# A change to a kernel

A Trainium2 kernel in raw Bass. Each change is traced through the code before it is run; then its result is given, and at the end why.

## The inputs

From the reference program:

~~~python
kernel_name = 'mk_audio_tower_d1_tok_audfeat512_r4_c40982'
~~~

The reference program's inputs, by name, type and shape:

~~~text
x: float32 [64, 125, 128]
L0_tok_Wf: float32 [128, 128]
L0_tok_bf: float32 [128]
L0_tok_Wi: float32 [128, 128]
L0_tok_bi: float32 [128]
L0_tok_Wh: float32 [128, 128]
L0_tok_bh: float32 [128]
L0_attn_W_slow: float32 [2576, 128]
L0_attn_W_out: float32 [128, 512]
L0_attn_ln_gamma: float32 [128]
L0_attn_ln_beta: float32 [128]
L0_ffn_weight: float32 [128, 128]
~~~

## The kernel

This version passes the check below. Parts that the changes do not touch are left out, as marked.

~~~python
import concourse.bass as bass
from concourse import mybir
from contextlib import ExitStack
F32 = mybir.dt.float32
BF16 = mybir.dt.bfloat16
U32 = mybir.dt.uint32
ALU = mybir.AluOpType
ACT = mybir.ActivationFunctionType
AX = mybir.AxisListType
N = 64
T = 125
TT = T + 1
TP = 128
C = 128
H, D = 8, 64
HD = H * D
PR = 5 * D + 2
NT = TP // 2
NS = NT // 2
# ... lines 20 to 26 stand in the diff
    def __call__(self, ins):
        ins.then_inc(self.sem, 1)
        self.n += 1
    def wait_for(self, n):
        self.eng.wait_ge(self.sem, self.start + n)
    def wait(self):
        self.wait_for(self.n)
    def link(self, ins):
        self(ins)
        self.wait()
# ... lines 37 to 45 stand in the diff
        def keep(name, shape, dt=F32):
            return ctx.enter_context(nc.sbuf_tensor(name, shape, dt))
        ident = keep("ident", [128, 128])
# ... lines 49 to 60 left out
        def sb(name, shape, dt=F32):
            return c.enter_context(nc.sbuf_tensor(name, shape, dt))
# ... lines 63 to 71 left out
def weights(nc, v, wsT, gates, biases, gam, bet, hT, mask):
    ident, identb, ones, consts, woT, wq, wmax = (v[k] for k in "ident identb ones consts woT wq wmax".split())
    W_slow, W_out = v["W_slow"], v["W_out"]
    with ExitStack() as c:
        def sb(name, shape, dt=F32):
            return c.enter_context(nc.sbuf_tensor(name, shape, dt))
        def sem(name):
            return c.enter_context(nc.semaphore(name))
        maskP = sb("maskP", [128, 128])
        rows = sb("rows", [128, 5, 4, C])
        brows = sb("brows", [2 * H, C])
        worows = sb("worows", [C, HD])
# ... lines 84 to 86 left out
        banks = [c.enter_context(nc.psum_tensor(f"turn{k}", [128, 512], F32)) for k in range(8)]
        loaded, consts_set, turned, copied, chain = (sem(s) for s in (
            "loaded", "consts_set", "turned", "copied", "w8_step"))
# ... lines 90 to 96 stand in the diff
                for par in range(2):
                    sp.dma_start(rows[D * par:D * par + D, kind, :, :],
                                 per_head[par::2, kind * D:(kind + 1) * D, :].rearrange("h d c -> d h c")
# ... lines 100 to 106 stand in the diff
            for k, name in enumerate(("bf", "bi", "bh")):
                sp.dma_start(biases[:, k:k + 1], v[name].rearrange("(p a) -> p a", a=1)).then_inc(loaded, 16)
            sp.dma_start(gam[:, :], v["gamma"].rearrange("(p a) -> p a", a=1)).then_inc(loaded, 16)
            sp.dma_start(bet[:, :], v["beta"].rearrange("(p a) -> p a", a=1)).then_inc(loaded, 16)
        @block.gpsimd
        def _(pool):
# ... lines 113 to 144 left out
        def _(act):
            act.preload_act_table_set("natural_log_exp_and_others")
            act.wait_ge(turned, 1)
            for kind in range(5):
                act.activation(wsT[:, kind * HD:(kind + 1) * HD], banks[kind][:, :], ACT.Copy)
            act.activation(wsT[:, 5 * HD:], banks[5][:, 0:2 * H], ACT.Copy)
            act.activation(woT[:, :, :].rearrange("p a b -> p (a b)"), banks[6][:, :], ACT.Copy).then_inc(copied, 1)
            act.wait_ge(copied, 1)
# ... lines 153 to 180 left out
def mingru(nc, v, gates, biases, hT):
    ident, one, bhh = v["ident"], v["one"], v["bhh"]
    G = 4
    NG = N // G
    W = G * T
# ... lines 186 to 189 left out
        def sb(name, shape, dt=F32):
            return c.enter_context(nc.sbuf_tensor(name, shape, dt))
        def sem(name):
            return c.enter_context(nc.semaphore(name))
        def pb(name):
            return c.enter_context(nc.psum_tensor(name, [128, 512], F32))
# ... lines 196 to 200 left out
        zr = [sb(f"zr{b}", [C, 2, W]) for b in range(2)]
        ex = [sb(f"ex{b}", [C, 2, W]) for b in range(2)]
# ... lines 203 to 215 left out
        x_turned, x_copied, z_made, act_step, dve_step, pool_step, edge, s_apart = (sem(s) for s in (
            "x_turned", "x_copied", "z_made", "gru_act", "gru_dve", "gru_pool", "edges", "waited"))
        AS, DS, PS = 5, 13, 6
        block = c.enter_context(nc.Block())
        @block.sync
        def _(sp):
            with sp.Fori(0, NG // 2) as i:
                for b in range(2):
                    sp.wait_ge(x_turned, i * 2 + 1)
                    apart(sp, s_apart)
                    sp.dma_start(xin[b][:, :, :], v["x"][bass.ds(i * (2 * G) + b * G, G), :, :]
                                 .rearrange("g t c -> t g c")).then_inc(x_in[b], 16)
# ... lines 228 to 249 left out
            def turn(g, b):
                act.wait_ge(x_turned, g + 2)
                if not isinstance(g, int) or g > 0:
                    act.wait_ge(z_made, g)
                act.activation(xT[b][:, :], px[b][:, 0:W], ACT.Copy).then_inc(x_copied, 1)
# ... lines 255 to 345 left out
        self.t, self.full, self.free = tensor, full, free
        self.uses = [(u.split("-")[0], int((u.split("-") + [0])[1])) for u in uses.split()]
    def before(self, i):
        if isinstance(i, int):
            return sum(min(max(i - lag, 0), NS) for _, lag in self.uses)
        return i * len(self.uses) - sum(lag for _, lag in self.uses)
# ... lines 352 to 356 left out
    def wait_emptied(self, eng, i, use):
        eng.wait_ge(self.free, self.index(i, use) + 2)
# ... lines 359 to 368 left out
def attention_setup(nc, v, wsT, gam, bet, hT, mask):
    ident, one, eps = v["ident"], v["one"], v["eps"]
    k_scr, y_scr, z_scr = v["k_scr"], v["y_scr"], v["z_scr"]
    B = 32
    U = 2 * 2 * H
    with ExitStack() as c:
        def sb(name, shape, dt=F32):
            return c.enter_context(nc.sbuf_tensor(name, shape, dt))
        def sem(name):
            return c.enter_context(nc.semaphore(name))
# ... lines 379 to 381 left out
        pair = range(2)
# ... lines 383 to 389 left out
        r_stored = [sem(f"r_stored{g}") for g in pair]
# ... lines 391 to 393 left out
        nmax = sb("nmax", [128, 3 * H])
        ek = [[sb(f"ek{g}{k}", [128, H, D]) for k in range(3)] for g in pair]
# ... lines 396 to 402 stand in the diff
        prod = sb("prod", [128, 2, B * B // 4])
        xid = sb("xid", [128, B, B])
# ... lines 405 to 407 left out
        yf = [sb(f"yf{g}", [128, 2 * H, D]) for g in pair]
        zf = [sb(f"zf{g}", [128, H, D]) for g in pair]
# ... lines 410 to 416 left out
        b4 = bank(4, "z0-2 r0 r1 Tr0 Tr1 ca0-1")
# ... lines 418 to 420 left out
        bn, bz = (b7, b0), (b4, b6)
        by, bc = ((b2, b3), (b5, b1)), ((b4, b5), (b2, b3))
        (s_hcol, s_var1, s_rstd1, s_var2, s_rstd2, s_yn, s_blog, s_bsum, s_sbeta, s_e, s_cc, s_kt, s_xT, s_xact,
         s_xpool, s_xi, s_apart, s_zeroed, s_dve, s_act) = (sem(s) for s in (
            "hcol_ready var1_ready rstd1_ready var2_ready rstd2_ready yn_ready beta_log beta_softplus sbeta_ready e_ready "
            "scales_ready kt_ready xT_ready xexp_act xexp_pool xi_reset waited zeroed dve_step act_step").split())
        k_stored = [sem(f"k_stored{g}") for g in pair]
# ... lines 428 to 433 stand in the diff
                ins = pe.matmul(out[rows, :], lhsT[rows, :], rhs_[rows, :], start=True, stop=True)
            return ins
        @block.sync
# ... lines 437 to 449 stand in the diff
                    for g in pair:
                        sp.dma_start(rows_of(v["res_scr"], i, g), res[g][:, :]).then_inc(r_stored[g], 16)
                if live[2]:
# ... lines 453 to 470 stand in the diff
                      *r_stored, s_kt, s_xact, s_xpool, s_xT):
                pe.sem_inc(s, 1)
            pe.wait_ge(s_zeroed, 7)
            def step(i, par, live):
                if live[0]:
                    pe.wait_ge(s_hcol, i + 1)
                    b0.wait_free(pe, i, "ph")
# ... lines 478 to 525 left out
                if live[0]:
                    for g in pair:
# ... lines 528 to 537 left out
                        for par_h, b in enumerate((b5, b6)):
                            b.wait_free(pe, i, f"A{g}")
                            apart(pe, s_apart)
                            rows = slice(D * par_h, D * par_h + D)
                            for kind in pair:
# ... lines 543 to 549 stand in the diff
                    b2.wait_emptied(pe, i, "Tq1")
                    for par_h, b in enumerate((b7, b1)):
                        b.wait_free(pe, i, "P")
                        apart(pe, s_apart)
                        rows = slice(D * par_h, D * par_h + D)
                        for g in pair:
                            for hp in range(4):
                                for a in pair:
                                    own = slice(N * a, N * a + N)
# ... lines 559 to 584 left out
        def _(act):
# ... lines 586 to 588 left out
            def step(i, par, live):
                chain = Tally(act, s_act, i * PER)
                if live[0]:
                    for g in pair:
                        ins = act.activation(hcol[g][:, :].rearrange("c (a n) -> c a n", a=2),
                                             hT[:, :, bass.ds(i * 4 + 2 * g, 2)].rearrange("c n a -> c a n"), ACT.Copy)
                    ins.then_inc(s_hcol, 1)
                if live[2]:
                    for g in pair:
# ... lines 598 to 606 stand in the diff
                    for g in pair:
                        act.wait_ge(var, i * 2 + g + 1)
# ... lines 609 to 612 left out
                def keep_y(g):
                    for kind, (b, use) in enumerate(zip(by[g], ("ya", "yb"))):
                        b.wait_full(act, i, f"{use}{g}")
                        act.activation(yi[g][:, kind * H:(kind + 1) * H, :].rearrange("p h d -> p (h d)"),
                                       b.t[:, :], ACT.Copy).then_inc(b.free, 1)
                if live[0]:
                    rsqrt(0, s_var1, s_rstd1)
# ... lines 620 to 628 stand in the diff
                    keep_y(0)
                if live[0]:
                    for g in pair:
                        bn[g].wait_full(act, i, f"pn{g}")
                        act.activation(nT[g][:, :], bn[g].t[:, 0:128], ACT.Identity, scale=gam[:, :], bias=bet[:, :]
                                       ).then_inc(bn[g].free, 1)
                if live[1]:
                    keep_y(1)
                if live[0]:
                    for g in pair:
# ... lines 639 to 641 left out
                        for k, b, use in ((1, b3, "k"), (2, b4, "r"), (0, b2, "q")):
                            b.wait_emptied(act, i, f"{use}{g}")
                            act.activation(ek[g][k][:, :, :], ek[g][k][:, :, :], ACT.Exp).then_inc(s_e, 1)
                            if k == 1:
                                act.wait_ge(s_bsum, i * 2 + g + 1)
                                act.activation(sbeta[g][:, :], sbeta[g][:, :], ACT.Exp, scale=-0.5
                                               ).then_inc(s_sbeta, 1)
                if live[0]:
# ... lines 650 to 657 stand in the diff
                            linv = lin[:, :, :].rearrange("p x (g k v) -> p g v k x", g=2, v=2)
                            cv = cexp[par][g][:, :, :].rearrange("p (k v) x -> p v k x", v=2)
                            for blk in range(4):
                                rows = slice(B * blk, B * blk + B)
                                act.activation(linv[rows, g, par_h, :, :],
                                               units[rows, :, B * (blk % 2):B * (blk % 2) + B], ACT.Copy)
                            for a in pair:
                                rows = slice(N * a, N * a + B)
# ... lines 666 to 670 left out
        def _(dve):
            MASK, SUBTRACT = (4, 5), (10, 15)
            dve.wait_ge(s_zeroed, 7)
            CB = B // 4
# ... lines 675 to 780 left out
        def _(pool):
# ... lines 782 to 789 left out
            def step(i, par, live):
# ... lines 791 to 793 left out
                if live[0]:
                    for g in pair:
                        pool.wait_ge(s_blog, i * 2 + g + 1)
# ... lines 797 to 803 stand in the diff
                                               ).then_inc(s_kt, 1)
                    pool.wait_ge(s_xT, i + 1)
                    apart(pool, s_apart)
# ... lines 807 to 1001 stand in the diff
    NTT = TT // 2
    with ExitStack() as c:
        def sb(name, shape, dt=F32):
            return c.enter_context(nc.sbuf_tensor(name, shape, dt))
        def sem(name):
            return c.enter_context(nc.semaphore(name))
        LB = 3
        assert NTT % LB == 0
        trio = range(LB)
        rows = [sb(f"hrows{b}", [128, HD]) for b in trio]
# ... lines 1012 to 1027 left out
        s_in = [sem(f"rows_in{b}") for b in trio]
        s_out = [sem(f"stored{b}") for b in trio]
        s_apart, s_t, s_hT, s_o, s_h2, s_var, s_rstd, s_act, s_dve, s_ln, s_a, s_b = (sem(s) for s in (
            "waited rows_turned hsT_ready product_ready h2_ready fvar_ready frstd_ready fact_step fdve_step ln_ready "
            "amax_turned amax_spread").split())
        with nc.Block() as block:
            @block.sync
            def _(sp):
                sp.dma_start(res[:, :, :], v["res_scr"][0:TT, :, :].rearrange("(j a) n c -> (a n) j c", a=2)
                             ).then_inc(s_res, 16)
                with sp.Fori(0, NTT // LB) as i:
# ... lines 1039 to 1053 stand in the diff
                                               ident[:, :])
                        ins.then_inc(s_t, 1)
# ... lines 1056 to 1062 left out
            def _(act):
                act.preload_act_table_set("natural_log_exp_and_others")
                with act.Fori(0, NTT // LB) as i:
                    for b in trio:
                        act.wait_ge(s_t, i * LB + b + 1 + 1)
                        act.wait_ge(s_o, i * LB + 1)
                        act.activation(hT[b][:, :, :].rearrange("p a b -> p (a b)"), pt[b][:, :], ACT.Copy
                                       ).then_inc(s_hT, 1)
                    act.wait_ge(s_var, i * LB + LB)
                    act.activation(lnv[:, :], mv[:, :, 1], ACT.Ln, bias=eps).then_inc(s_act, 1)
                    act.wait_ge(s_act, i + 1)
                    act.activation(rstd[:, :], lnv[:, :], ACT.Exp, scale=-0.5).then_inc(s_rstd, 1)
# ... lines 1075 to 1103 left out
        s_qt, s_qT, s_p, s_f, s_e, s_c = (sem(s) for s in (
            "q_turned qT_ready linear_ready fin_ready e_step chain_step").split())
# ... lines 1106 to 1124 left out
            def _(act):
                act.preload_act_table_set("natural_log_exp_and_others")
                with act.Fori(0, NTT // LB) as i:
                    for b in trio:
                        act.wait_ge(s_qt, i * LB + b + 1)
                        act.wait_ge(s_p, i * LB + 1)
                        act.activation(qT[b][:, :], pt[b][:, 0:64].bitcast(BF16), ACT.Copy).then_inc(s_qT, 1)
# ... lines 1132 to 1156 left out
            def _(sp):
                with sp.Fori(0, NTT // LB) as i:
                    for b in trio:
                        sp.wait_ge(s_f, i * LB + b + 1 + 1)
                        apart(sp, s_apart)
                        for a in range(2):
                            sp.dma_start(out[:, bass.ds(i * (2 * LB) + 2 * b + a, 1), :].rearrange("n a c -> (a n) c"),
                                         fin[b][N * a:N * a + N, :]).then_inc(s_out[b], 16)
                for b in trio:
                    sp.wait_ge(s_out[b], 32 * (NTT // LB) + 1)
# ... lines 1167 to 1181 left out
~~~

## The check

Each version is built for the chip and then run in the instruction-level simulator with its race detector on. The run must end, and the outputs must be finite and agree with the reference within bounds. A version can fail by a data race, a semaphore race, a deadlock, NaN or inf, wrong values, a read of memory that it has not written, or a refusal by the build. The simulator fills memory that was never written with NaN and refuses most reads of bytes that still belong to an earlier tile.

## Change 1, to the kernel above

~~~diff
--- before.py
+++ after.py
@@ -20,7 +20,6 @@
 EPS = 1e-5
 CUT = 40.0
 FP8_MAX = 448.0
-HP = 4
 class Tally:
     def __init__(self, eng, sem, start=0):
         self.eng, self.sem, self.n, self.start = eng, sem, 0, start
@@ -37,9 +36,9 @@
 def apart(eng, sem):
     eng.sem_inc(sem, 1)
 def audio_layer(nc, x, Wf, bf, Wi, bi, Wh, bh, W_slow, W_out, gamma, beta, weight, out):
-    k_scr = nc.dram_tensor("k_scr", (TP, N, HD), F32, kind="Internal").ap()
-    y_scr = nc.dram_tensor("y_scr", (TP, N, HD), F32, kind="Internal").ap()
-    z_scr = nc.dram_tensor("z_scr", (TP, N, HD), F32, kind="Internal").ap()
+    k_scr = nc.dram_tensor("k_scr", (128, TP, 4, N), F32, kind="Internal").ap()
+    y_scr = nc.dram_tensor("y_scr", (N, TP, HD), F32, kind="Internal").ap()
+    z_scr = nc.dram_tensor("z_scr", (N, TP, HD), F32, kind="Internal").ap()
     res_scr = nc.dram_tensor("res_scr", (TP, N, C), F32, kind="Internal").ap()
     ctx = ExitStack()
     with ctx:
@@ -90,7 +89,7 @@
         amax_t, amax_b = sem("amax_turned"), sem("amax_spread")
         per_head = W_slow.rearrange("(h r) c -> h r c", r=PR)
         block = c.enter_context(nc.Block())
-        NLOAD = 10 + 2 + 1 + 1 + 3 + 3 + 2
+        NLOAD = 10 + 2 + 2 + 1 + 3 + 3 + 2
         @block.sync
         def _(sp):
             for kind in range(5):
@@ -100,7 +99,9 @@
                                  ).then_inc(loaded, 16)
             for r in range(2):
                 sp.dma_start(brows[H * r:H * r + H, :], per_head[:, 5 * D + r, :]).then_inc(loaded, 16)
-            sp.dma_start(worows[:, :], W_out).then_inc(loaded, 16)
+            for b in range(2):
+                sp.dma_start(worows[:, 256 * b:256 * b + 256].rearrange("c (q i) -> c q i", q=4),
+                             W_out.rearrange("c (q b i) -> c b q i", q=4, b=2)[:, b, :, :]).then_inc(loaded, 16)
             sp.dma_start(w8[:, :], v["weight"]).then_inc(loaded, 16)
             for k, name in enumerate(("Wf", "Wi", "Wh")):
                 sp.dma_start(gates[:, k, :], v[name]).then_inc(loaded, 16)
@@ -396,7 +397,8 @@
         sums = [sb(f"sums{g}", [128, 3 * H]) for g in pair]
         cc = [sb(f"cc{g}", [128, 3 * H]) for g in pair]
         kt = [[sb(f"kt{g}{k}", [128, H, D]) for k in range(3)] for g in pair]
-        kT = [[sb(f"kT{g}{k}", [128, 4, 128]) for k in range(3)] for g in pair]
+        kT = [[sb(f"kT{g}{k}", [128, 4, 128]) for k in range(2)] for g in pair]
+        rT = [sb(f"rT{g}", [128, 2, 4, N]) for g in pair]
         lin = sb("lin", [128, B, U])
         lt = sb("lt", [128, B, B])
         xi = sb("xi", [128, B, B])
@@ -428,6 +430,10 @@
         y_stored = [sem(f"y_stored{g}") for g in pair]
         z_stored = [sem(f"z_stored{g}") for g in pair]
         block = c.enter_context(nc.Block())
+        def by_parity(rows):
+            return rows.rearrange("p (b q) d -> p q b d", b=2)
+        def by_pair(b):
+            return b[:, :].rearrange("p (q b d) -> p q b d", q=4, b=2)
         def per_tau(pe, out, lhsT, rhs_):
             for a in pair:
                 rows = slice(N * a, N * a + N)
@@ -437,13 +443,16 @@
         def _(sp):
             def rows_of(scr, i, g):
                 return scr[bass.ds(i * 4 + 2 * g, 2), :, :].rearrange("a n c -> (a n) c")
+            def store(scr, i, g, src, done):
+                for a in pair:
+                    sp.dma_start(scr[:, bass.ds(i * 4 + 2 * g + a, 1), :].rearrange("n a c -> (n a) c"),
+                                 src[N * a:N * a + N, :, :].rearrange("p h d -> p (h d)")).then_inc(done, 16)
             def step(i, par, live):
                 if live[2]:
                     for g in pair:
                         b7.wait_emptied(sp, i, f"fb{g}")
                         apart(sp, s_apart)
-                        sp.dma_start(rows_of(y_scr, i - 2, g), yf[g][:, H:, :].rearrange("p h d -> p (h d)")
-                                     ).then_inc(y_stored[g], 16)
+                        store(y_scr, i - 2, g, yf[g][:, H:, :], y_stored[g])
                 if live[0]:
                     b0.wait_emptied(sp, i, "ph")
                     apart(sp, s_apart)
@@ -453,18 +462,17 @@
                     for g in pair:
                         bz[g].wait_emptied(sp, i, f"z{g}")
                         apart(sp, s_apart)
-                        sp.dma_start(rows_of(z_scr, i - 2, g), zf[g][:, :, :].rearrange("p h d -> p (h d)")
-                                     ).then_inc(z_stored[g], 16)
+                        store(z_scr, i - 2, g, zf[g], z_stored[g])
                 if live[0]:
                     for g in pair:
-                        sp.wait_ge(s_kt, (i * 2 + g) * 3 + 3 + 1)
+                        b4.wait_emptied(sp, i, f"Tr{g}")
                         apart(sp, s_apart)
-                        sp.dma_start(rows_of(k_scr, i, g), kt[g][2][:, :, :].rearrange("p h d -> p (h d)")
+                        sp.dma_start(k_scr[:, bass.ds(i * 4 + 2 * g, 2), :, :], rT[g][:, :, :, :]
                                      ).then_inc(k_stored[g], 16)
             pipeline(sp, step)
             for g in pair:
-                for s in (r_stored, k_stored, y_stored, z_stored):
-                    sp.wait_ge(s[g], 16 * NS + 1)
+                for s, each in ((r_stored, 16), (k_stored, 16), (y_stored, 32), (z_stored, 32)):
+                    sp.wait_ge(s[g], each * NS + 1)
         @block.tensor
         def _(pe):
             for s in (*(b.free for b in (b0, b1, b2, b3, b4, b5, b6, b7)), *k_stored, *y_stored, *z_stored,
@@ -543,7 +551,7 @@
                                 for hp in range(4):
                                     for a in pair:
                                         col = (kind * 4 + hp) * N
-                                        own = kT[g][1 + kind][rows, hp, N * a:N * a + N]
+                                        own = rT[g][rows, a, hp, :] if kind else kT[g][1][rows, hp, N * a:N * a + N]
                                         ins = pe.matmul(b.t[N * a:N * a + N, col:col + N], own, own,
                                                         start=True, stop=True)
                             ins.then_inc(b.full, 1)
@@ -598,9 +606,11 @@
                         for kind, (b, use) in enumerate(((b6, "fa"), (b7, "fb"))):
                             b.wait_full(act, i, f"{use}{g}")
                             if kind == 0:
-                                act.wait_ge(y_stored[g], (i - 2) * 16 + 1)
-                            act.activation(yf[g][:, kind * H:(kind + 1) * H, :].rearrange("p h d -> p (h d)"),
-                                           b.t[:, :], ACT.Copy).then_inc(b.free, 1)
+                                act.wait_ge(y_stored[g], (i - 2) * 32 + 1)
+                                act.activation(yf[g][:, 0:H, :].rearrange("p h d -> p (h d)"), b.t[:, :], ACT.Copy
+                                               ).then_inc(b.free, 1)
+                            else:
+                                act.activation(by_parity(yf[g][:, H:, :]), by_pair(b.t), ACT.Copy).then_inc(b.free, 1)
                 if live[1]:
                     spread(act, lambda o, s: act.activation(o, s, ACT.Copy), i, live[2], 0, s_xact)
                 def rsqrt(k, var, ready):
@@ -620,9 +630,8 @@
                 if live[2]:
                     for g in pair:
                         bz[g].wait_full(act, i, f"z{g}")
-                        act.wait_ge(z_stored[g], (i - 2) * 16 + 1)
-                        act.activation(zf[g][:, :, :].rearrange("p h d -> p (h d)"), bz[g].t[:, :], ACT.Copy
-                                       ).then_inc(bz[g].free, 1)
+                        act.wait_ge(z_stored[g], (i - 2) * 32 + 1)
+                        act.activation(by_parity(zf[g][:, :, :]), by_pair(bz[g].t), ACT.Copy).then_inc(bz[g].free, 1)
                 if live[0]:
                     rsqrt(1, s_var2, s_rstd2)
                 if live[1]:
@@ -650,8 +659,14 @@
                     for g in pair:
                         for k, b, use in ((1, b3, "Tk"), (2, b4, "Tr"), (0, b2, "Tq")):
                             b.wait_full(act, i, f"{use}{g}")
-                            act.activation(kT[g][k][:, :, :].rearrange("p a b -> p (a b)"), b.t[:, :], ACT.Copy
-                                           ).then_inc(b.free, 1)
+                            if k == 2:
+                                act.wait_ge(k_stored[g], i * 16 + 1)
+                                act.activation(rT[g][:, :, :, :].rearrange("p a q n -> p q a n"),
+                                               b.t[:, :].rearrange("p (q a n) -> p q a n", q=4, a=2), ACT.Copy
+                                               ).then_inc(b.free, 1)
+                            else:
+                                act.activation(kT[g][k][:, :, :].rearrange("p a b -> p (a b)"), b.t[:, :], ACT.Copy
+                                               ).then_inc(b.free, 1)
                         for par_h, b in enumerate((b5, b6)):
                             b.wait_full(act, i, f"A{g}")
                             units = b.t[:, :].rearrange("p (u x) -> p u x", u=8)
@@ -797,7 +812,6 @@
                         pool.tensor_tensor(sbeta[g][:, :], sbeta[g][:, :], bcut[g][:, 1, :], ALU.subtract
                                            ).then_inc(s_bsum, 1)
                         pool.wait_ge(s_cc, i * 2 + g + 1)
-                        pool.wait_ge(k_stored[g], i * 16 + 1)
                         for k in (1, 2, 0):
                             pool.tensor_tensor(kt[g][k][:, :, :], ek[g][k][:, :, :],
                                                cc[g][:, k * H:(k + 1) * H, None].broadcast_to([128, H, D]), ALU.mult
@@ -807,195 +821,286 @@
                     pool.tensor_copy(xi[:, :, :], xid[:, :, :]).then_inc(s_xi, 1)
             pipeline(pool, step)
 def recurrence(nc, k_scr, y_scr, z_scr, ident):
-    RING = 2
-    ROWS = 16
-    def shared_products(n):
-        return n // 3 if n >= 8 else 0
-    def shared_scalings(n):
-        return n * 3 // 10 if n >= 4 else 0
+    RING = 4
+    SLOTS = 10
+    NX = 16
+    NM = N // 4
+    NPASS = 2
+    TPASS = TP // NPASS
+    def rows_of(n, m):
+        return 32 * min(4, n - 4 * m)
+    def plan(n):
+        pieces = -(-n // 4)
+        shared = int(pieces * 0.38)
+        done = [((k + 1) * 0.62, "dve") for k in range(pieces - shared)]
+        done += [((k + 1) * 1.25 + 0.3, "pool") for k in range(shared)]
+        return [e for _, e in sorted(done)]
+    plans = [plan(t + 1) for t in range(N)]
+    halves = [-(-len(p) // 2) for p in plans]
+    def before(t, engine):
+        return sum(p.count(engine) for p in plans[:t])
+    EACH = sum(len(p) for p in plans)
+    DVES, POOLS = before(N, "dve"), before(N, "pool")
+    COEFS = sum("pool" in p for p in plans)
     with ExitStack() as c:
         def sb(name, shape, dt=F32):
             return c.enter_context(nc.sbuf_tensor(name, shape, dt))
         def sem(name):
             return c.enter_context(nc.semaphore(name))
-        heads = range(HP)
-        ring = range(RING)
-        ks = sb("ks", [TT, N, HP, D])
-        ys = sb("ys", [TT, N, HP, D])
-        zr = [sb(f"zring{r}", [TT, HP, 2, D]) for r in ring]
-        hr = [sb(f"hring{r}", [TT, HP, D]) for r in ring]
-        prod = [sb(f"rprod{h}", [TT, N, D]) for h in heads]
-        nm = [sb(f"nm{h}", [TT, 1]) for h in heads]
-        den = [sb(f"den{h}", [TT, 2]) for h in heads]
-        coef = [sb(f"coef{h}", [TT, N]) for h in heads]
-        h0 = sb("h0", [TT, D])
-        dots = [c.enter_context(nc.psum_tensor(f"dots{h}", [128, 512], F32)) for h in heads]
-        expo = [sb(f"expo{h}", [TT, D]) for h in heads]
-        ph = [c.enter_context(nc.psum_tensor(f"hsum{h}", [128, 512], F32)) for h in heads]
-        s_h0, s_end, s_apart = sem("h0_set"), sem("pass_ended"), sem("waited")
-        s_k = [sem(f"k_loaded{r}") for r in range(N // ROWS)]
-        s_y = [sem(f"y_loaded{r}") for r in range(N // ROWS)]
+        def pb(name):
+            return c.enter_context(nc.psum_tensor(name, [128, 512], F32))
+        groups, ring = range(2), range(RING)
+        ks = sb("ks", [128, 4, NX, 4, N])
+        ys = sb("ys", [128, 4, NM, 4, D])
+        yp = [[sb(f"yprod{g}{s}", [128, 8 * D]) for s in range(SLOTS)] for g in groups]
+        xm = [[sb(f"xmask{g}{x}", [128, 8 * N]) for x in range(2)] for g in groups]
+        qs = [sb(f"qstat{g}", [128, 16 + 32 * NX]) for g in groups]
+        ex = [sb(f"expo{g}", [128, 2 * D]) for g in groups]
+        zr = [sb(f"zring{r}", [128, 4 * D]) for r in ring]
+        hr = [sb(f"hring{r}", [128, 4 * D]) for r in ring]
+        nm, den, rden = ([sb(f"{n}{g}", [128, 2]) for g in groups] for n in ("nm", "den", "rden"))
+        coef = [sb(f"coef{g}", [128, 8 * NM]) for g in groups]
+        own = sb("own", [128, 8])
+        pick = sb("pick", [128, 48])
+        fold4 = sb("fold4", [128, 4, 32])
+        h0 = sb("h0", [128, 2 * D])
+        xb = [[pb(f"xdots{g}{x}") for x in range(2)] for g in groups]
+        dq = [pb(f"dots{g}") for g in groups]
+        ac = [pb(f"hsum{g}") for g in groups]
+        s_set, s_end, s_apart, s_mask = sem("rec_set"), sem("pass_ended"), sem("waited"), sem("masks_set")
+        s_k, s_y0, s_y1 = sem("k_loaded"), sem("y_first"), sem("y_rest")
         s_z = [sem(f"z_loaded{r}") for r in ring]
         s_st = [sem(f"h_stored{r}") for r in ring]
-        s_max, s_exp, s_fold, s_dve, s_part, s_dots, s_coef, s_mix, s_amix, s_h = (
-            [sem(f"{n}{h}") for h in heads] for n in
-            "max_ready exp_ready h_folded rec_dve products_shared dots_ready coef_ready mix_ready act_mix_ready "
-            "h_ready".split())
-        def parts(t):
-            return sum(shared_products(u + 1) > 0 for u in range(t + 1))
-        def mixes(t):
-            return sum(shared_scalings(u + 1) > 0 for u in range(t + 1))
-        PARTS, MIXES = parts(N - 1), mixes(N - 1)
-        NPASS = H // HP
+        (s_max, s_exp, s_rden, s_qt, s_qs, s_x, s_xm, s_d, s_coef, s_yd, s_yp, s_ys, s_fold) = (
+            [sem(f"{n}{g}") for g in groups] for n in
+            "max_ready exp_ready rden_ready qT_turned q_placed cross_dots cross_masked dots_ready coef_copied "
+            "mix_dve mix_pool mix_summed h_ready".split())
+        slots = [(t, g) for t in range(N) for g in groups]
         LR = N // RING
         block = c.enter_context(nc.Block())
+        def q_places(g, b):
+            return (qs[g][D * b:D * b + D, 16:].rearrange("p (x w) -> p x w", w=32)[:, :, 0:16]
+                    .rearrange("p x (q r b) -> p r q x b", q=4, r=2)[:, :, :, :, b])
+        def dots_of(g):
+            return dq[g][:, 0:8 * NM].rearrange("p (q r m) -> p q r m", q=4, r=2)
         @block.sync
         def _(sp):
             for r in ring:
                 sp.sem_inc(s_st[r], 1)
             sp.sem_inc(s_end, 1)
             with sp.Fori(0, NPASS) as p:
-                cols = bass.ds(p * (HP * D), HP * D)
+                taus = bass.ds(p * TPASS, TPASS)
                 sp.wait_ge(s_end, p + 1)
                 apart(sp, s_apart)
                 def load_z(t):
-                    sp.dma_start(zr[t % RING][:, :, 0, :], z_scr[0:TT, t, cols].rearrange("p (h d) -> p h d", h=HP)
+                    sp.dma_start(zr[t % RING][:, :], z_scr[t, taus, :].rearrange("a (b c) -> (a b) c", b=2)
                                  ).then_inc(s_z[t % RING], 16)
+                for q in range(4):
+                    sp.dma_start(ks[:, q, :, :, :], k_scr[:, bass.ds(p * TPASS + q * NX, NX), :, :]
+                                 ).then_inc(s_k, 16)
                 for t in range(RING):
                     load_z(t)
-                for r in range(N // ROWS):
-                    part = slice(r * ROWS, (r + 1) * ROWS)
-                    for dst, src, done in ((ks, k_scr, s_k), (ys, y_scr, s_y)):
-                        sp.dma_start(dst[:, part, :, :].rearrange("p n h d -> p n (h d)"), src[0:TT, part, cols]
-                                     ).then_inc(done[r], 16)
+                for m0, m1, done in ((0, 4, s_y0), (4, NM, s_y1)):
+                    for s4 in range(4):
+                        for q in range(4):
+                            sp.dma_start(ys[32 * s4:32 * s4 + 32, q, m0:m1, :, :].rearrange("p m h d -> p m (h d)"),
+                                         y_scr[4 * m0 + s4:4 * m1:4, bass.ds(p * TPASS + q * NX, NX), :]
+                                         .rearrange("m x (b c) -> (x b) m c", b=2)).then_inc(done, 16)
                 for t in range(N):
-                    for h in heads:
-                        sp.wait_ge(s_fold[h], p * N + t + 1)
+                    for g in groups:
+                        sp.wait_ge(s_fold[g], p * (2 * N) + 2 * t + 2)
                     apart(sp, s_apart)
-                    sp.dma_start(z_scr[0:TT, t, cols], hr[t % RING][:, :, :].rearrange("p h d -> p (h d)")
+                    sp.dma_start(z_scr[t, taus, :].rearrange("a (b c) -> (a b) c", b=2), hr[t % RING][:, :]
                                  ).then_inc(s_st[t % RING], 16)
                     if t + RING < N:
                         load_z(t + RING)
             for r in ring:
                 sp.wait_ge(s_st[r], 16 * LR * NPASS + 1)
+        @block.tensor
+        def _(pe):
+            pe.wait_ge(s_mask, 6)
+            pe.wait_ge(s_set, 3 + 2 * SLOTS)
+            with pe.Fori(0, NPASS) as p:
+                def turn(t, g):
+                    pe.wait_ge(s_exp[g], p * (2 * N) + 2 * t + 2)
+                    for r in range(2):
+                        for b in range(2):
+                            ins = pe.matmul(dq[g][D * b:D * b + D, 128 + D * r:128 + D * r + D],
+                                            ex[g][:, D * r:D * r + D],
+                                            ident[:, :].rearrange("p (m b) -> p b m", b=2)[:, b, :],
+                                            start=True, stop=True)
+                    ins.then_inc(s_qt[g], 1)
+                def cross(t, g):
+                    n = t + 1
+                    if t == 0:
+                        pe.wait_ge(s_k, p * 64 + 64)
+                    pe.wait_ge(s_qs[g], p * (2 * N) + 2 * t + 2)
+                    for xh in range(2):
+                        for odd in range(2):
+                            for xt in range(4):
+                                x = xh * 8 + xt * 2 + odd
+                                at = 32 * x if odd else 32 * x + 16
+                                ins = pe.matmul(xb[g][xh][32 * xt:32 * xt + 32, 0:8 * n], qs[g][:, at:at + 32],
+                                                ks[:, :, x, 2 * g:2 * g + 2, 0:n], start=not odd, stop=bool(odd))
+                        ins.then_inc(s_x[g], 1)
+                def gather(t, g):
+                    n = t + 1
+                    for xh in range(2):
+                        pe.wait_ge(s_xm[g], p * (2 * N) + 2 * t + xh + 1)
+                        for s4 in range(min(4, n)):
+                            ins = pe.matmul(dots_of(g)[32 * s4:32 * s4 + 32, :, :, 0:-(-(n - s4) // 4)],
+                                            pick[:, 0:32] if xh else pick[:, 16:48],
+                                            xm[g][xh][:, 0:8 * n].rearrange("p (j s) -> p j s", j=8)[:, :, s4::4],
+                                            start=not xh, stop=bool(xh))
+                    ins.then_inc(s_d[g], 1)
+                def mix(t, g, part):
+                    order = plans[t]
+                    for m in range(0, halves[t]) if part == 0 else range(halves[t], len(order)):
+                        done = 1 + order[:m].count(order[m])
+                        if order[m] == "dve":
+                            pe.wait_ge(s_yd[g], p * DVES + before(t, "dve") + done)
+                        else:
+                            pe.wait_ge(s_yp[g], p * POOLS + before(t, "pool") + done)
+                        for q in range(4):
+                            ins = pe.matmul(ac[g][32 * q:32 * q + 32, 0:2 * D], fold4[:, rows_of(t + 1, m) // 32 - 1, :],
+                                            yp[g][m % SLOTS][:, 2 * D * q:2 * D * q + 2 * D],
+                                            start=(m == 0), stop=(m == len(order) - 1))
+                        ins.then_inc(s_ys[g], 1)
+                for k, (t, g) in enumerate(slots):
+                    turn(t, g)
+                    cross(t, g)
+                    if k:
+                        mix(*slots[k - 1], 1)
+                    gather(t, g)
+                    mix(t, g, 0)
+                mix(*slots[-1], 1)
+                for g in groups:
+                    pe.wait_ge(s_fold[g], p * (2 * N) + 2 * N)
+                pe.sem_inc(s_end, 1)
         @block.scalar
         def _(act):
             act.preload_act_table_set("natural_log_exp_and_others")
-            act.wait_ge(s_h0, 1 + RING)
-            slots = [(t, h) for t in range(N) for h in heads]
+            act.wait_ge(s_set, 3 + 2 * SLOTS)
             with act.Fori(0, NPASS) as p:
-                def exponentials(t, h):
-                    act.wait_ge(s_max[h], p * N + t + 1)
-                    src = hr[(t - 1) % RING][:, h, :] if t else h0[:, :]
-                    act.activation(expo[h][:, :], src, ACT.Exp, bias=nm[h][:, :],
-                                   accum_out=den[h][:, 0:1]).then_inc(s_exp[h], 1)
+                def exponentials(t, g):
+                    act.wait_ge(s_max[g], p * N + t + 1)
+                    for r in range(2):
+                        src = hr[(t - 1) % RING][:, (2 * g + r) * D:(2 * g + r + 1) * D] if t else h0[:, r * D:r * D + D]
+                        act.activation(ex[g][:, r * D:r * D + D], src, ACT.Exp, bias=nm[g][:, r:r + 1],
+                                       accum_out=den[g][:, r:r + 1]).then_inc(s_exp[g], 1)
                 exponentials(*slots[0])
-                for k, (t, h) in enumerate(slots):
-                    n = t + 1
-                    if k + 1 < len(slots):
+                exponentials(*slots[1])
+                coefs = 0
+                for k, (t, g) in enumerate(slots):
+                    act.wait_ge(s_qt[g], p * N + t + 1)
+                    for b in range(2):
+                        act.activation(q_places(g, b), dq[g][D * b:D * b + D, 128:256]
+                                       .rearrange("p (r q x) -> p r q x", r=2, q=4), ACT.Copy).then_inc(s_qs[g], 1)
+                    if "pool" in plans[t]:
+                        act.wait_ge(s_d[g], p * N + t + 1)
+                        act.activation(coef[g][:, :], dq[g][:, 0:8 * NM], ACT.Copy).then_inc(s_coef[g], 1)
+                    if 1 <= k < len(slots) - 1:
                         exponentials(*slots[k + 1])
-                    if t % ROWS == 0 and h == 0:
-                        act.wait_ge(s_y[t // ROWS], p * 16 + 16)
-                    act.wait_ge(s_dots[h], p * N + n)
-                    act.activation(coef[h][:, 0:n], dots[h][0:TT, 0:n], ACT.Identity, scale=den[h][:, 1:2],
-                                   bias=h0[:, 0:1]).then_inc(s_coef[h], 1)
-                    act.wait_ge(s_coef[h], p * N + n)
-                    for s in range(n - shared_scalings(n), n):
-                        ins = act.activation(prod[h][:, s, :], ys[:, s, h, :], ACT.Identity,
-                                             scale=coef[h][:, s:s + 1], bias=h0[:, 0:1])
-                    if shared_scalings(n):
-                        ins.then_inc(s_amix[h], 1)
         @block.vector
         def _(dve):
-            dve.memset(h0[:, :], 0.0).then_inc(s_h0, 1)
-            for r in ring:
-                dve.memset(zr[r][:, :, 1, :], 0.0).then_inc(s_h0, 1)
-            dve.wait_ge(s_h0, 1 + RING)
+            dve.memset(pick[:, :], 0.0).then_inc(s_mask, 1)
+            cols = ident[:, :].rearrange("p (g j b) -> p g j b", g=8, j=8)
+            dve.tensor_reduce(own[:, :], cols.rearrange("p g j b -> p j g b"), AX.XY, ALU.add).then_inc(s_mask, 1)
+            dve.wait_ge(s_mask, 1)
+            dve.tensor_reduce(pick[:, 16:32].rearrange("p (g b) -> p g b", g=8), cols.rearrange("p g j b -> p g b j"),
+                              AX.X, ALU.add).then_inc(s_mask, 1)
+            for r in range(4):
+                ins = dve.tensor_reduce(fold4[:, r, :], ident[:, 0:32 * r + 32].rearrange("p (s i) -> p i s", i=32),
+                                        AX.X, ALU.add)
+            ins.then_inc(s_mask, 1)
+            for g in groups:
+                dve.memset(dq[g][:, 0:8 * NM], 0.0).then_inc(s_mask, 1)
+            dve.wait_ge(s_mask, 6)
+            dve.wait_ge(s_set, 3 + 2 * SLOTS)
             with dve.Fori(0, NPASS) as p:
-                steps = [Tally(dve, s_dve[h], p * (2 * N)) for h in heads]
-                slots = [(t, h) for t in range(N) for h in heads]
-                def fold(t, h):
-                    dve.wait_ge(s_h[h], p * N + t + 1)
-                    if h == 0:
+                def find_max(t, g):
+                    src = hr[(t - 1) % RING][:, 2 * g * D:2 * g * D + 2 * D] if t else h0[:, :]
+                    dve.tensor_reduce(nm[g][:, :], src.rearrange("p (r d) -> p r d", r=2), AX.X, ALU.max, negate=True
+                                      ).then_inc(s_max[g], 1)
+                def multiply(t, g, part):
+                    order = plans[t]
+                    for m in range(0, halves[t]) if part == 0 else range(halves[t], len(order)):
+                        if order[m] != "dve":
+                            continue
+                        if t == 0:
+                            dve.wait_ge(s_y0, p * 256 + 256)
+                        if t == 16:
+                            dve.wait_ge(s_y1, p * 256 + 256)
+                        dve.wait_ge(s_d[g], p * N + t + 1)
+                        if "pool" in order:
+                            dve.wait_ge(s_coef[g], p * COEFS + sum("pool" in o for o in plans[:t]) + 1)
+                        if m >= SLOTS:
+                            dve.wait_ge(s_ys[g], p * EACH + sum(len(o) for o in plans[:t]) + m - SLOTS + 1)
+                        rows = slice(0, rows_of(t + 1, m))
+                        dve.tensor_tensor(yp[g][m % SLOTS][rows, :].rearrange("p (q r d) -> p q r d", q=4, r=2),
+                                          ys[rows, :, m, 2 * g:2 * g + 2, :],
+                                          dots_of(g)[rows, :, :, m][:, :, :, None].broadcast_to([rows.stop, 4, 2, D]),
+                                          ALU.mult).then_inc(s_yd[g], 1)
+                def fold(t, g):
+                    dve.wait_ge(s_ys[g], p * EACH + sum(len(o) for o in plans[:t + 1]))
+                    dve.wait_ge(s_rden[g], p * N + t + 1)
+                    if g == 0:
+                        dve.wait_ge(s_z[t % RING], p * (16 * LR) + 16 * (t // RING) + 16)
                         dve.wait_ge(s_st[t % RING], p * (16 * LR) + 16 * (t // RING) + 1)
-                    dve.tensor_reduce(hr[t % RING][:, h, :],
-                                      ph[h][0:TT, 0:2 * D].rearrange("p (a d) -> p d a", a=2) if t else
-                                      ph[h][0:TT, 0:D].rearrange("p (a d) -> p d a", a=1), AX.X, ALU.add
-                                      ).then_inc(s_fold[h], 1)
-                def find_max(t, h):
-                    src = h0[:, :]
-                    if t:
-                        fold(t - 1, h)
-                        dve.wait_ge(s_fold[h], p * N + t)
-                        src = hr[(t - 1) % RING][:, h, :]
-                    dve.tensor_reduce(nm[h][:, :], src, AX.X, ALU.max, negate=True).then_inc(s_max[h], 1)
-                find_max(*slots[0])
-                for k, (t, h) in enumerate(slots):
+                    for r in range(2):
+                        own_h = slice((2 * g + r) * D, (2 * g + r + 1) * D)
+                        dve.scalar_tensor_tensor(out=hr[t % RING][:, own_h], in0=ac[g][:, r * D:r * D + D],
+                                                 scalar=rden[g][:, r:r + 1], in1=zr[t % RING][:, own_h],
+                                                 op0=ALU.mult, op1=ALU.add).then_inc(s_fold[g], 1)
+                    if t + 1 < N:
+                        dve.wait_ge(s_fold[g], p * (2 * N) + 2 * t + 2)
+                        find_max(t + 1, g)
+                for g in groups:
+                    find_max(0, g)
+                for k, (t, g) in enumerate(slots):
                     n = t + 1
-                    step = steps[h]
-                    if k + 1 < len(slots):
-                        find_max(*slots[k + 1])
-                    if t % ROWS == 0 and h == 0:
-                        dve.wait_ge(s_k[t // ROWS], p * 16 + 16)
-                    dve.wait_ge(s_exp[h], p * N + n)
-                    step(dve.reciprocal(den[h][:, 1:2], den[h][:, 0:1]))
-                    own = n - shared_products(n)
-                    step.link(dve.tensor_tensor(prod[h][:, 0:own, :], ks[:, 0:own, h, :],
-                                                expo[h][:, None, :].broadcast_to([TT, own, D]), ALU.mult))
-                    if own < n:
-                        dve.wait_ge(s_part[h], p * PARTS + parts(t))
-                    dve.tensor_reduce(dots[h][0:TT, 0:n], prod[h][:, 0:n, :], AX.X, ALU.add).then_inc(s_dots[h], 1)
-                for h in heads:
-                    fold(N - 1, h)
-                assert all(s.n == 2 * N for s in steps)
+                    if k:
+                        multiply(*slots[k - 1], 1)
+                    dve.wait_ge(s_exp[g], p * (2 * N) + 2 * t + 2)
+                    dve.reciprocal(rden[g][:, :], den[g][:, :]).then_inc(s_rden[g], 1)
+                    for xh in range(2):
+                        dve.wait_ge(s_x[g], p * (2 * N) + 2 * t + xh + 1)
+                        dve.tensor_tensor(xm[g][xh][:, 0:8 * n].rearrange("p (j s) -> p j s", j=8),
+                                          xb[g][xh][:, 0:8 * n].rearrange("p (j s) -> p j s", j=8),
+                                          own[:, :, None].broadcast_to([128, 8, n]), ALU.mult).then_inc(s_xm[g], 1)
+                    if k:
+                        fold(*slots[k - 1])
+                    multiply(t, g, 0)
+                multiply(*slots[-1], 1)
+                fold(*slots[-1])
         @block.gpsimd
         def _(pool):
+            pool.memset(h0[:, :], 0.0).then_inc(s_set, 1)
+            for g in groups:
+                pool.memset(qs[g][:, :], 0.0).then_inc(s_set, 1)
+                for s in range(SLOTS):
+                    pool.memset(yp[g][s][:, :], 0.0).then_inc(s_set, 1)
+            pool.wait_ge(s_set, 3 + 2 * SLOTS)
             with pool.Fori(0, NPASS) as p:
-                slots = [(t, h) for t in range(N) for h in heads]
-                def products(t, h):
-                    n = t + 1
-                    own = n - shared_products(n)
-                    if own < n:
-                        if t % ROWS == 0 and h == 0:
-                            pool.wait_ge(s_k[t // ROWS], p * 16 + 16)
-                        pool.wait_ge(s_exp[h], p * N + n)
-                        pool.tensor_tensor(prod[h][:, own:n, :], ks[:, own:n, h, :],
-                                           expo[h][:, None, :].broadcast_to([TT, n - own, D]), ALU.mult
-                                           ).then_inc(s_part[h], 1)
-                for k, (t, h) in enumerate(slots):
-                    n = t + 1
-                    if k + 1 < len(slots):
-                        products(*slots[k + 1])
-                    if t % ROWS == 0 and h == 0:
-                        pool.wait_ge(s_y[t // ROWS], p * 16 + 16)
-                    pool.wait_ge(s_coef[h], p * N + n)
-                    own = n - shared_scalings(n)
-                    pool.tensor_tensor(prod[h][:, 0:own, :], ys[:, 0:own, h, :],
-                                       coef[h][:, 0:own, None].broadcast_to([TT, own, D]), ALU.mult
-                                       ).then_inc(s_mix[h], 1)
-        @block.tensor
-        def _(pe):
-            pe.wait_ge(s_h0, 1 + RING)
-            with pe.Fori(0, NPASS) as p:
-                for t in range(N):
-                    for h in heads:
-                        pe.wait_ge(s_z[t % RING], p * (16 * LR) + 16 * (t // RING) + 16)
-                        if t:
-                            pe.wait_ge(s_fold[h], p * N + t)
-                        pe.matmul(ph[h][0:TT, 0:2 * D], ident[0:TT, 0:TT],
-                                  zr[t % RING][:, h, :, :].rearrange("p a d -> p (a d)"), start=True, stop=False)
-                        pe.wait_ge(s_mix[h], p * N + t + 1)
-                        if shared_scalings(t + 1):
-                            pe.wait_ge(s_amix[h], p * MIXES + mixes(t))
-                        for s in range(0, t + 1, 2):
-                            m = min(2, t + 1 - s)
-                            ins = pe.matmul(ph[h][0:TT, 0:m * D], ident[0:TT, 0:TT],
-                                            prod[h][:, s:s + m, :].rearrange("p s d -> p (s d)"),
-                                            start=False, stop=(s + m == t + 1))
-                        ins.then_inc(s_h[h], 1)
-                for h in heads:
-                    pe.wait_ge(s_fold[h], p * N + N)
-                pe.sem_inc(s_end, 1)
+                copied = 0
+                for t, g in slots:
+                    order = plans[t]
+                    if "pool" not in order:
+                        continue
+                    if t == 16:
+                        pool.wait_ge(s_y1, p * 256 + 256)
+                    for m, engine in enumerate(order):
+                        if engine != "pool":
+                            continue
+                        pool.wait_ge(s_coef[g], p * COEFS + sum("pool" in o for o in plans[:t]) + 1)
+                        if m >= SLOTS:
+                            pool.wait_ge(s_ys[g], p * EACH + sum(len(o) for o in plans[:t]) + m - SLOTS + 1)
+                        rows = slice(0, rows_of(t + 1, m))
+                        scale = coef[g][rows, :].rearrange("p (q r m) -> p q r m", q=4, r=2)[:, :, :, m]
+                        pool.tensor_tensor(yp[g][m % SLOTS][rows, :].rearrange("p (q r d) -> p q r d", q=4, r=2),
+                                           ys[rows, :, m, 2 * g:2 * g + 2, :],
+                                           scale[:, :, :, None].broadcast_to([rows.stop, 4, 2, D]), ALU.mult
+                                           ).then_inc(s_yp[g], 1)
 def finish(nc, v):
     ident, identb, ones, woT, wq, wmax, eps = (v[k] for k in "ident identb ones woT wq wmax eps".split())
     z_scr, out = v["z_scr"], v["out"]
@@ -1039,15 +1144,17 @@
                     for b in trio:
                         sp.wait_ge(s_t, i * LB + 1)
                         apart(sp, s_apart)
-                        sp.dma_start(rows[b][:, :], z_scr[bass.ds(i * (2 * LB) + 2 * b, 2), :, :]
-                                     .rearrange("a n c -> (a n) c")).then_inc(s_in[b], 16)
+                        for a in range(2):
+                            sp.dma_start(rows[b][N * a:N * a + N, :],
+                                         z_scr[:, bass.ds(i * (2 * LB) + 2 * b + a, 1), :].rearrange("n a c -> (n a) c")
+                                         ).then_inc(s_in[b], 16)
             @block.tensor
             def _(pe):
                 for s in (s_t, s_hT, s_h2, s_o):
                     pe.sem_inc(s, 1)
                 with pe.Fori(0, NTT // LB) as i:
                     for b in trio:
-                        pe.wait_ge(s_in[b], i * 16 + 16)
+                        pe.wait_ge(s_in[b], i * 32 + 32)
                         pe.wait_ge(s_hT, i * LB + 1)
                         for k in range(4):
                             ins = pe.transpose(pt[b][:, k * 128:(k + 1) * 128], rows[b][:, k * 128:(k + 1) * 128],
~~~

### Trace

1. Hunks in order.
 - `HP` goes.
 - `k_scr` becomes (128, TP, 4, N); `y_scr` and `z_scr` become (N, TP, HD).
 - `worows` loads in two DMAs; NLOAD rises by 1.
 - `kT[g][2]` becomes `rT[g]` [128, 2, 4, 64].
 - sp stores y and z in two DMAs each; the k store reads `rT`.
 - The A matmuls read `rT`.
 - act writes `yf` and `zf` through `by_parity`, and fills `rT`.
 - Pool loses its `k_stored` wait.
 - `recurrence` is rewritten: 8 PSUM banks, new semaphores, two passes of 64 taus.
 - `finish` loads rows with two DMAs and waits 32 per trip.

2. Head order. `by_parity` writes head slot b*4+q from source head 2q+b, so column b*256+q*64+d. `worows` column 256b+64q+i takes W_out column (q b i), the same permutation. The loads count 2 where there was 1, and NLOAD goes from `2 + 1` to `2 + 2`. These agree.

3. Stores. Each y or z store adds 2*16 = 32. act waits `(i - 2) * 32 + 1`; at i=2 that is the initial 1, at i=3 it is 33, both DMAs of trip 0. The end waits for `each * NS + 1`. A full count from both DMAs covers the caveat that intermediate counts prove nothing, which the Trainium skill's DMA page states.

4. `rT`. act waits for the Tr bank and `k_stored[g] >= i*16+1`, then copies. sp waits `b4.wait_emptied(sp, i, f"Tr{g}")` and stores. Trip i therefore overwrites only after store i-1. PE's A reads of trip i-1 precede the Tr transposes of trip i on PE. Closed, apart from omitted PE lines.

5. Does pool still have an order before rewriting `kt[g][2]`? Its only remaining reader is PE's transpose. act waits Tk, Tr and Tq full in trip i-1, then performs the exps of trip i. Pool waits `s_cc`, which needs those exps' sums. The order survives. Any other use of `kT[g][2]` in the omitted lines around P cannot be seen.

6. Space. ks and ys take 65536 B each, yp 20*2048 = 40960, xm 8192, qs 4224, zr and hr 8192, the rest about 3.3 KB: near 196000 B. The old prod, ks and ys alone were 196608 B. PSUM has xb 4, dq 2, ac 2: exactly eight banks.

7. Layout of the recurrence. Partition (a b) has tau a and parity b. `turn` gives dq[64b+d, 128+64r+m] = ex[2m+b, 64r+d]. `q_places` puts it at column 16+32x+(q r b) in row half b, source (r q x); both views are [64,2,4,16].
 Even x uses columns 32x+16..32x+48: data first, then 16 zeros. Odd x uses 32x..32x+32: zeros, then data. So xb partition is 16*(x%8)+(q r b). The highest even slice, x=14, ends at 496, and x=15 ends at 512 of 528. Zeros come from pool's memset, awaited through `s_set` at 1+2*(1+10) = 23 = 3+2*10.

8. Mask and gather. `own[p,j]` is 1 where (p%16)//2 == j, selecting matching (q r). `pick[p,16+(g b)]` is 1 where p//16==g and p%2==b. xh=0 uses `pick[:, 16:48]`, landing on rows 0–15; xh=1 uses `pick[:, 0:32]`, rows 16–31. Thus dots row is 32*s4+(x b), column (q r m), with s=4m+s4. ys is loaded as 32*s4+(x b) from rows `4*m0+s4:4*m1:4`; this matches. At t=0 only s4=0 is written; act's full copy of 128 columns is safe because dve memsets dq.

9. Mix. `fold4` sums rows p%32 over the valid quadrants only; stale rows of yp are finite (memset or older products) and meet zeros. ac[32q+(x b)] equals partition 2a+b for a=16q+x, matching zr. Scaling by `rden` after the sum equals the old scaling before it.

10. Do accumulation groups clear each other? cross starts four quadrants, then accumulates into the same four. gather starts per quadrant s4, then adds xh=1 with no turn between. turn shares dq's bank, but it comes a step later. In ac, each q is one quadrant and the two halves of mix are interrupted only by other banks. The Trainium skill's PSUM page scopes the clear to bank and quadrant, so sums survive.

11. Bank conflicts on dq[g]. turn(t+1,g) waits `s_exp`, which follows find_max, fold(t,g), all `s_ys`, hence every multiply and the coef copy. gather waits `s_xm`, after `s_x`, after `s_qs`, so act's read is over. When a plan has pool pieces dve waits `s_coef` before reading dq, so act and dve do not read that bank together. xb has a bank per xh with separate increments. fold reads ac[g] while PE can only work on ac[1-g].

12. Deadlock at trip k. PE: turn k, cross k, mix k-1 second half, gather k, mix k first half. DVE: multiply k-1 second half, masks k, fold k-1, multiply k first half. act: q copy k, coef k, exp k+1.
 gather k needs masks k, which need exp k, issued at act's trip k-1 (or initially for 0 and 1). exp k+1 needs fold k-1, which needs mix k-1, placed before gather k. No cycle. At t=63 there are 16 pieces, 6 of pool, halves 8; piece 10 waits piece 0 in the first half. Good. The tail mixes and folds slot 127.

13. Slot reuse below 10 pieces: dve's multiply follows its own fold(t-1,g), which waited all `s_ys`; pool's follows `s_coef`, downstream of the same fold. Pool never waits `s_y0`, yet dve's wait at t=0 reaches it through products, mix, fold, exp and coef. At t=16 both wait `s_y1` at 256 = 16 DMAs*16.

14. Ring. fold waits `s_z` 16*(t//4)+16 and `s_st` 16*(t//4)+1; sp loads t+4 after both folds of t (2t+2). Pass two starts on `s_end` = 2, after PE saw 128 `s_fold` increments per group. Taus differ between passes.

15. Legality. GpSimd reads only SBUF (coef, ys); each vector op has one PSUM tensor. Output starts 0/32/64/96. Widths reach 8*64 = 512 columns. gather's output [32,4,2,c] and moving [128,8,c] differ in rank but hold equal counts; the builder's view is unknown. Taus 126–127 now enter; they were already computed and stored, and no later line reads their result.

16. `finish`: 2 DMAs per row tile, waiting `i*32+32`; row order (a n) is kept.

17. No fault stands. The riskiest new access is turn rewriting dq[g], closed by `pe.wait_ge(s_exp[g], p * (2 * N) + 2 * t + 2)`. The remaining doubt is omitted `kT[g][2]` uses and matmul shape rules. The forecast is a pass.

Verdict before the run: it passes the check (chance of passing: 80 in 100).

### Result

The version passed the check. It also gave the right result on a Trainium2 chip.

## Why change 1 passed

A near version failed with a data race:

~~~text
PsumBankConflict: PSUM bank conflict (core 0): DVE READ(dots0) and the earlier Activation READ(dots0) both use PSUM bank 4, partitions 0-31, and nothing orders them: the earlier instruction is Activation instruction #2348 and engine DVE is only synchronized with Activation instructions through #2347.
Prior Instruction I-17708 : ACT Activation wait:S[dots_ready0]>=R[Activation_tmp_17699] out=[dt.float32@coef0_set:[[128, 128], [1, 128]]] in=[dt.float32@dots0_set:[[512, 128], [1, 128]], 0, 1, 0] func=ActivationFunctionType.Copy  update:S[coef_copied0]++1
[cut]
~~~

From that version to this one:

~~~diff
--- before.py
+++ after.py
@@ -1033,4 +1033,6 @@
                             dve.wait_ge(s_y1, p * 256 + 256)
                         dve.wait_ge(s_d[g], p * N + t + 1)
+                        if "pool" in order:
+                            dve.wait_ge(s_coef[g], p * COEFS + sum("pool" in o for o in plans[:t]) + 1)
                         if m >= SLOTS:
                             dve.wait_ge(s_ys[g], p * EACH + sum(len(o) for o in plans[:t]) + m - SLOTS + 1)
~~~

The near version broke at PSUM bank `dots{g}`, which can have two readers after `gather` finishes. When a plan has a Pool piece, ScalarE copies `dq[g][:, 0:8 * NM]` into `coef[g]` (`s_coef`), because GpSimd cannot read PSUM. VectorE's `multiply` reads the same bank through `dots_of(g)`. Both wait for the same event, `s_d[g]`, so `s_d` alone lets them start together.

The line that keeps them apart is, under `if "pool" in order:`, `dve.wait_ge(s_coef[g], p * COEFS + sum("pool" in o for o in plans[:t]) + 1)`. The near version lacked exactly these two lines. Its message names the DVE read and the Activation read of `dots0` in bank 4, partitions 0-31. The Activation instruction is the `dots_ready0` waiter that writes `coef0` and increments `coef_copied0`.

The deciding rule is in the message and in the Trainium skill's PSUM page: two engines may not be in one bank and 32-partition quadrant at once, reads against reads included.

Slots without a Pool piece have no coefficient copy, so no wait is needed there. The later rewrite of the bank by `turn` is held by `s_exp`, which follows `fold` and all the multiplies. This version gave the right result on the chip; the near version on a chip is not run.

The trace in hindsight. The forecast was right. Step 11 decided it: "When a plan has pool pieces dve waits `s_coef` before reading dq" is the very line the near version lacked.

Step 8 reaches a true conclusion but ties act's full copy to t=0, where no such copy runs. `plan(n)` has its first Pool piece at three pieces, int(1.14) = 1, so the first copy is at t=8. The memset of `dq` still covers unwritten columns there.

Step 17 ranked `turn` as riskiest; the near version's failure came instead from the missing `s_coef` wait. Step 5 rested on left-out lines about `kt[g][2]`, and step 15 left the builder's view of the ranks open. The pass settles both for this build and run.

To carry over. When work on a PSUM result is split so that one engine copies it out for GpSimd while another reads it in place, check that the second reader waits for the copy, since a shared "result ready" semaphore does not order two readers of one bank.
